# Head attention followed by two local-attention and gated feed-forward layers

A Trainium2 kernel in raw Bass, and a series of changes to it. Each change is traced through the code, then its result is given.

`make_constants` builds identity matrices and small constants, then `head_attention` runs 16 sequences of 512 tokens through sixteen-head attention, and `layers` runs two further layers of masked local attention and a gated feed-forward part. In `layers` each sequence is cut into four tiles of 128 tokens; the tensor engine transposes, projects and scores into PSUM, the vector engine does the row maxima and most subtractions, the scalar engine does the exponentials and most evacuations, gpsimd does the norms and powers, and sync carries the DMAs. The two-bank PSUM tensor `SB` holds, in turn, the masks with the scores and the transposed probabilities of one half of the heads. The first and last sequences of each layer are peeled and the middle ones run in a hardware loop. Hand-overs between engines, and many between dependent instructions of one engine, are counted semaphores; in the tile loops their targets are computed from the tile number, and the waits for constants and weights have fixed targets.

## The inputs

The reference program's inputs, by name, type and shape:

~~~text
L0_attn_x: float32 [16, 512, 256]
L0_attn_Wq: float32 [256, 256]
L0_attn_bq: float32 [256]
L0_attn_Wk: float32 [256, 256]
L0_attn_bk: float32 [256]
L0_attn_Wv: float32 [256, 256]
L0_attn_bv: float32 [256]
L0_attn_Wo: float32 [256, 256]
L0_attn_bo: float32 [256]
L0_ffn_wqkv: float32 [2, 256, 1536]
L0_ffn_q_scale: float32 [2, 64]
L0_ffn_k_scale: float32 [2, 64]
L0_ffn_wo: float32 [2, 512, 256]
L0_ffn_ln_g: float32 [2, 256]
L0_ffn_ln_b: float32 [2, 256]
L0_ffn_w1: float32 [2, 256, 1364]
L0_ffn_b1: float32 [2, 1364]
L0_ffn_w2: float32 [2, 682, 256]
L0_ffn_b2: float32 [2, 256]
~~~

## The kernel

This version passes the check below. Parts that the changes do not touch are left out, as marked.

~~~python
from contextlib import ExitStack
import numpy as np
import concourse.bass as bass
from concourse import mybir
F32 = mybir.dt.float32
F32R = mybir.dt.float32r
BF16 = mybir.dt.bfloat16
ACT = mybir.ActivationFunctionType
ALU = mybir.AluOpType
AX = mybir.AxisListType
P = 128
SEQS, SEQ, CH = 16, 512, 256
TILES = SEQ // P
CT = CH // P
HEADS, HDIM = 16, 16
JH = HEADS // CT
UNITS = TILES * TILES
EPS = 1e-5
TERMS = [(0, 0), (0, 1), (1, 0), (1, 1), (0, 2), (2, 0), (1, 2), (2, 1)]
def need(engine, sem, value):
    if not (isinstance(value, int) and value <= 0):
        engine.wait_ge(sem, value)
def lagged(n, u, lag, steps):
    return (n, 0, u - lag) if u >= lag else (n - 1, 1, u - lag + steps)
def exists(n):
    return not isinstance(n, int) or 0 <= n < SEQS
def less_at_of(ready_at, u):
    return [(i, 1) for i in range(4) if u == ready_at[i] + 2] + [(i, 0) for i in range(4) if u == ready_at[i] + 1]
def head_attention(nc, ctx, x_in, w, x_out, consts, W0=None, raw=None):
    ident, identr, half = consts["ident"], consts["identr"], consts["minus_half"]
    ones_row, minus_identb = consts["ones_row"], consts["minus_identb"]
    def sb(name, shape, dtype=F32):
        return ctx.enter_context(nc.sbuf_tensor("a_" + name, shape, dtype))
    def sem(name):
        return ctx.enter_context(nc.semaphore("a_" + name))
    def bank(name, shape=(P, 512)):
        return ctx.enter_context(nc.psum_tensor("a_" + name, list(shape), F32))
# ... lines 38 to 48 left out
    NE = 4
# ... lines 50 to 57 left out
    normed = [sb(f"n{i}", [P, CH]) for i in range(2)]
    S = bank("S", (P, HEADS, P))
    O = bank("O", (P, CT + 1, P))
    ZI = O[:, CT]
    YZ = bank("YZ", (P, 2, CH))
    Y = YZ[:, 0]
    Z = YZ[:, 1, :P]
    B = [bank("B0"), bank("B1")]
    s_w = sem("weights_loaded")
    s_w0 = sem("next_weights_loaded")
    s_x = sem("x_loaded")
    s_xr = [sem(f"x_rows_loaded{i}") for i in range(2)]
    s_bo = sem("bias_terms")
# ... lines 71 to 73 left out
    s_xT = sem("xT_evacuated")
    s_part = sem("part")
    s_less = sem("less_part")
    s_vv = sem("v_evacuated")
    s_pack = [[sem(f"packed_{n}{i}") for n in "qk"] for i in range(2)]
    s_S = sem("scores")
    s_nm = sem("negmax")
    s_sub = sem("scores_less_max")
    s_exp = sem("exp")
    s_zt = sem("z_tree")
    s_z = sem("z")
    s_zr = sem("z_reciprocal")
    s_zi = sem("zinv")
# ... lines 87 to 97 left out
    PACKED = 16 * 2 * len(TERMS)
    T_AT, V_AT, V_OUT_AT = 0, (12, 13, 14, 14), (14, 15)
    QK_AT = ((1, 2), (4, 5), (6, 8), (9, 10))
    READY_AT = tuple(at[1] for at in QK_AT)
    PARTS = 3
    DVE_HEADS = 11
    PACK_AT = tuple(u + 2 for u in READY_AT)
    X_AT = 2
    LAST_LAG = 9
# ... lines 107 to 125 left out
    ORDER = part_count_order()
    LESS = [(i, part) for u in range(UNITS) for i, part in less_at_of(READY_AT, u)]
# ... lines 128 to 130 left out
    def _(sp):
        def load_x(n):
            sp.dma_start(x_tok[:], x_in[bass.ts(n, 1), :, :].rearrange("a (t p) c -> p (a t) c", p=P)
                         ).then_inc(s_x, 16)
        def load_rows(n, qt):
            need(sp, s_r, TILES * n + qt - 1)
            sp.dma_start(x_res[qt % 2][:], x_in[bass.ts(n, 1), qt * P:(qt + 1) * P, :].rearrange("a p c -> p (a c)")
                         ).then_inc(s_xr[qt % 2], 16)
        def pack(n, par, i):
            which, ot = divmod(i, CT)
            sp.wait_ge(s_part, part_count(n, i, 2))
            for t, (of_k, of_q) in enumerate(TERMS):
                part = of_k if which else of_q
                sp.dma_start(qk8[par][which][16 * t:16 * t + 16, :, ot], parts[which][:, part, ot]
                             ).then_inc(s_pack[par][which], 16)
        for dst, name in ((wq, "Wq"), (wk, "Wk"), (wv, "Wv"), (wo, "Wo")):
            sp.dma_start(dst[:], w[name].rearrange("(k p) o -> p k o", p=P)).then_inc(s_w, 16)
        sp.dma_start(bq[:], w["bq"]).then_inc(s_w, 16)
        sp.dma_start(bk[:], w["bk"]).then_inc(s_w, 16)
        sp.dma_start(bv_rows[:], w["bv"].partition_broadcast(P)).then_inc(s_w, 16)
        sp.dma_start(bo_row[:], w["bo"].unsqueeze(0)).then_inc(s_w, 16)
        load_x(0)
        sp.wait_ge(s_bo, 5)
        for t in range(3):
            sp.dma_start(bo_rows[t:t + 1], bo_terms[0:1, t]).then_inc(s_bor, 16)
        if W0 is not None:
            start_layer_loads(sp, W0, w, 0, s_w0)
            load_raw(sp, raw, w, 0, s_w0)
        sp.wait_ge(s_pt, CT)
        load_x(1)
        for i in range(4):
            pack(0, 0, i)
        def one(n, par, r):
            for u in units_of(n):
                if u == X_AT and exists(n) and exists(n + 2):
                    sp.wait_ge(s_pt, 8 * (n + 1) + CT)
                    load_x(n + 2)
                if u % TILES == TILES - 1 and exists(n):
                    load_rows(n, u // TILES)
                if u in PACK_AT and exists(n) and exists(n + 1):
                    pack(n + 1, 1 - par, PACK_AT.index(u))
                nn, back, uu = lagged(n, u, 9, UNITS)
                if uu % TILES == TILES - 1 and exists(nn):
                    qt = uu // TILES
                    sp.wait_ge(s_n, TILES * nn + qt + 1)
                    sp.dma_start(x_out[bass.ts(nn, 1), qt * P:(qt + 1) * P, :].rearrange("a p c -> p (a c)"),
                                 normed[qt % 2][:]).then_inc(s_out[qt % 2], 16)
        sequences(sp, one)
        for i in range(2):
            sp.wait_ge(s_out[i], 16 * SEQS * TILES // 2)
        if W0 is not None:
            sp.wait_ge(s_w0, 16 * (LAYER_LOADS + 1))
    @block.gpsimd
    def _(pool):
        def sum_heads(n, u):
            U = UNITS * n + u
            e = probs[u % NE]
            need(pool, s_zt, 2 * U)
            pool.wait_ge(s_exp, 4 * U + 4)
            nc.gpsimd.tensor_tensor(z8[:], e[:, 0:8], e[:, 8:16], ALU.add).then_inc(s_zt, 1)
            pool.wait_ge(s_zt, 2 * U + 1)
            need(pool, s_z, U - 3)
            nc.gpsimd.tensor_tensor(z4[u % 4][:], z8[:, 0:4], z8[:, 4:8], ALU.add).then_inc(s_zt, 1)
        def normalise(n, u):
            e = probs[u % NE][:, DVE_HEADS:]
            pool.wait_ge(s_zi, UNITS * n + u + 1)
            nc.gpsimd.tensor_tensor(e, e, zinv[u % 2][:].unsqueeze(1).to_broadcast([P, HEADS - DVE_HEADS, P]),
                                    ALU.mult).then_inc(s_pp, 1)
        def rstd_of(n, qt):
            m = TILES * n + qt
            pool.wait_ge(s_st, 3 * m + 3)
            need(pool, s_n, m - 1)
            nc.gpsimd.tensor_tensor(rstd[qt % 2][:], vareps[qt % 2][:], half[:, 0:1], ALU.pow).then_inc(s_rs, 1)
        nc.gpsimd.memset(ones_b[:], 1.0).then_inc(s_pz, 1)
        for i in range(2):
            nc.gpsimd.memset(v_pad[i][:], 0.0).then_inc(s_pz, 1)
        def one(n, par, r):
            for u in units_of(n):
                nn, back, uu = lagged(n, u, 3, UNITS)
                if exists(nn):
                    normalise(nn, uu)
                if exists(n):
                    sum_heads(n, u)
                nn, back, uu = lagged(n, u, 7, UNITS)
                if uu % TILES == TILES - 1 and exists(nn):
                    rstd_of(nn, uu // TILES)
        sequences(pool, one)
    @block.scalar
    def _(act):
        def evacuate_xT(n):
            for ct in range(CT):
                act.wait_ge(s_pt, 8 * n + ct + 1)
                nc.scalar.activation(xT[:, ct], B[ct][:], ACT.Copy).then_inc(s_xT, 1)
        def part_of_qk(n, i, part):
            which, ot = divmod(i, CT)
            if part == 0:
                act.wait_ge(s_pt, 8 * n + 3 + i)
            else:
                act.wait_ge(s_less, less_count(n, i, part - 1))
            nc.scalar.activation(parts[which][:, part, ot], B[ot][:], ACT.Identity,
                                 bias=(bq, bk)[which][:, ot:ot + 1]).then_inc(s_part, 1)
        act.wait_ge(s_w, 16 * 8)
        evacuate_xT(0)
        for i, part in ORDER:
            part_of_qk(0, i, part)
        def normalise_rows(nn, qt):
            m = TILES * nn + qt
            act.wait_ge(s_sh, m + 1)
            need(act, s_out[qt % 2], 16 * (2 * nn + qt // 2))
            nc.scalar.activation(normed[qt % 2][:], resid[qt % 2][:], ACT.Identity, bias=shift[qt % 2][:, 0:1],
                                 scale=rstd[qt % 2][:, 0:1]).then_inc(s_n, 1)
        def one(n, par, r):
            for u in units_of(n):
                if exists(n):
                    U = UNITS * n + u
                    need(act, s_av, U - NE + 1)
                    for b in range(4):
                        hs = slice(4 * b, 4 * b + 4)
                        act.wait_ge(s_sub, 4 * U + b + 1)
                        nc.scalar.activation(probs[u % NE][:, hs], S[:, hs], ACT.Exp, scale=HDIM ** -0.5).then_inc(s_exp, 1)
                parts_now = parts_at(u) if exists(n) and exists(n + 1) else []
                if exists(n) and exists(n + 1) and u == T_AT + 1:
                    evacuate_xT(n + 1)
                for i, part in parts_now[:-1]:
                    part_of_qk(n + 1, i, part)
                nn, back, uu = lagged(n, u, 3, UNITS)
                if uu % TILES == TILES - 1 and exists(nn):
                    qt = uu // TILES
                    act.wait_ge(s_av, UNITS * nn + uu + 1)
                    need(act, s_Y, TILES * nn + qt - 1)
                    nc.scalar.activation(oT[qt % 2][:], O[:, 0:CT], ACT.Copy).then_inc(s_oT, 1)
                for i, part in parts_now[-1:]:
                    part_of_qk(n + 1, i, part)
                nn, back, uu = lagged(n, u, 9, UNITS)
                if uu % TILES == TILES - 1 and exists(nn):
                    normalise_rows(nn, uu // TILES)
        sequences(act, one)
    @block.vector
    def _(dve):
        def evacuate_v(n, par, j):
            need(dve, s_av, UNITS * (n - 1))
            dve.wait_ge(s_pt, 8 * n + 7 + j)
            src = B[j][:].rearrange("p (t h e d) -> p t h e d", t=2, e=2, d=HDIM)
            bias = bv_rows[:].rearrange("p (h e d) -> p h e d", e=2, d=HDIM)
            for e in range(2):
                last = nc.vector.tensor_tensor(
                    v_pad[par][:, 2 * j:2 * j + 2, :, 48 * e:48 * e + HDIM], src[:, :, :, e],
                    bias[:, :, e].unsqueeze(1).to_broadcast([P, 2, HEADS // 2, HDIM]), ALU.add)
            last.then_inc(s_vv, 1)
# ... lines 280 to 290 left out
        def one(n, par, r):
            for u in units_of(n):
                if exists(n):
                    U = UNITS * n + u
# ... lines 295 to 301 left out
                if exists(nn):
                    U = UNITS * nn + uu
# ... lines 304 to 333 left out
                if uu % TILES == TILES - 1 and exists(nn):
# ... lines 335 to 339 left out
                    dve.wait_ge(s_st, 3 * m + 2)
                    nc.vector.tensor_scalar(vareps[qt % 2][:], mv[qt % 2][:, 1:2], EPS, None, ALU.add).then_inc(s_st, 1)
                nn, back, uu = lagged(n, u, 6, UNITS)
                if uu % TILES == TILES - 1 and exists(nn):
# ... lines 344 to 350 left out
    def _(pe):
# ... lines 352 to 374 left out
        def less_part(n, i, part):
            which, ot = divmod(i, CT)
            pe.wait_ge(s_part, part_count(n, i, part))
            nc.tensor.matmul(B[ot][:], minus_identb[:], parts[which][:, part, ot], start=False, stop=True,
                             skip_group_check=True).then_inc(s_less, 1)
        def project_v(n, tile, k):
            j, t = divmod(tile, 2)
# ... lines 382 to 396 left out
        def scores_bank(n, par, r, u, b):
            U = UNITS * n + u
# ... lines 399 to 410 left out
        def less_max(U, u):
            pe.wait_ge(s_nm, U + 1)
            for b in range(4):
                nc.tensor.matmul(S[:, 4 * b:4 * b + 4], identr[:],
                                 negmax[u % 2][:].unsqueeze(1).to_broadcast([P, 4, P]),
                                 start=False, stop=True, skip_group_check=True).then_inc(s_sub, 1)
        def times_v(nn, uu, pn, part):
            qt, kt = uu // TILES, uu % TILES
            t, e = divmod(part, 2)
            if part == 0:
                if kt == 0:
                    need(pe, s_oT, TILES * nn + qt)
                pe.wait_ge(s_p, UNITS * nn + uu + 1)
                if uu == 0:
                    pe.wait_ge(s_vv, 2 * nn + 2)
            if part == 2 * (DVE_HEADS // JH):
                pe.wait_ge(s_pp, UNITS * nn + uu + 1)
            for g in range(4):
                last = nc.tensor.matmul(
                    O[32 * g:32 * g + 32, t], v_pad[pn][:, kt, 4 * t + g, 32 * e:32 * e + 32],
                    probs[uu % NE][:, JH * t + 2 * g + e], start=(kt == 0 and t == 0 and e == 0),
                    stop=(kt == TILES - 1 and e == 1 and t == 1), tile_position=(0, 32 * g),
                    skip_group_check=True)
            if part == 3:
                last.then_inc(s_av, 1)
        def sum_z(nn, uu):
            U = UNITS * nn + uu
# ... lines 438 to 499 left out
        sequences(pe, one)
def make_constants(nc, ctx):
    def sb(name, shape, dtype=F32):
        return ctx.enter_context(nc.sbuf_tensor("c_" + name, shape, dtype))
    c = {"ident": sb("ident", [P, P]), "identr": sb("identr", [P, P], F32R),
         "identb": sb("identb", [P, P], BF16), "minus_identb": sb("minus_identb", [P, P], BF16),
         "minus_half": sb("half", [P, 16]), "ones_row": sb("ones", [1, P])}
    s_i = ctx.enter_context(nc.semaphore("c_identity"))
    with nc.Block() as block:
        @block.gpsimd
        def _(pool):
            nc.gpsimd.memset(c["minus_half"][:], -0.5).then_inc(s_i, 1)
            nc.gpsimd.memset(c["ones_row"][:], 1.0).then_inc(s_i, 1)
            nc.gpsimd.memset(c["ident"][:], 0.0).then_inc(s_i, 1)
            pool.wait_ge(s_i, 3)
            nc.gpsimd.affine_select(out=c["ident"][:], in_=c["ident"][:], compare_op=ALU.not_equal, fill=1.0, base=0,
                                    pattern=[[-1, P]], channel_multiplier=1).then_inc(s_i, 1)
        @block.vector
        def _(dve):
            dve.wait_ge(s_i, 4)
            nc.vector.tensor_copy(c["identr"][:], c["ident"][:]).then_inc(s_i, 1)
            nc.vector.tensor_copy(c["identb"][:], c["ident"][:]).then_inc(s_i, 1)
            nc.vector.tensor_scalar(c["minus_identb"][:], c["ident"][:], -1.0, None, ALU.mult).then_inc(s_i, 1)
            dve.wait_ge(s_i, 7)
    return c
LAYERS = 2
LHEADS, LDIM = 8, 64
INNER = LHEADS * LDIM
HID = int(CH * 4 * 2 / 3)
CHUNKS = -(-HID // P)
HC = -(-HID // CHUNKS)
LAST = HID - (CHUNKS - 1) * HC
ALL_SEQS = LAYERS * SEQS
ALL_TILES = ALL_SEQS * TILES
MASKED = -1e30
PAIRS = INNER // P
IH = INNER // P
def layer_of(n):
    return n // SEQS
def load_layer(nc, ctx, tag):
    def sb(name, shape, dtype=F32):
        return ctx.enter_context(nc.sbuf_tensor(f"w{tag}_" + name, shape, dtype))
    return {"o": sb("o", [P, IH, CH]), "w2": sb("w2", [P, CHUNKS, CH]),
            "b1": sb("b1", [P, 2, CHUNKS]), "ln_g": sb("g", [P, CT]), "ln_b": sb("b", [P, CT])}
LAYER_LOADS = 7
SPLITS = [("wqkv", 0), ("w1", 0), ("wqkv", 1), ("w1", 1)]
# ... lines 546 to 560 left out
def layers(nc, ctx, x_a, x_b, y_out, w, W, raw, consts):
    ident, half, identb = consts["ident"], consts["minus_half"], consts["identb"]
    def sb(name, shape, dtype=F32):
        return ctx.enter_context(nc.sbuf_tensor("b_" + name, shape, dtype))
    def sem(name):
        return ctx.enter_context(nc.semaphore("b_" + name))
    def bank(name, shape=(P, 512)):
        return ctx.enter_context(nc.psum_tensor("b_" + name, list(shape), F32))
# ... lines 569 to 576 left out
    HIGH, LOW = 0, 1
# ... lines 578 to 580 left out
    hT1 = [sb(f"hT1{i}", [P, 2, P + 2], F32R) for i in range(2)]
    sq = sb("sq", [P, 2, LHEADS, LDIM])
    t1 = [sb(f"t1{i}", [P, LHEADS, LDIM]) for i in range(2)]
    t2 = [sb(f"t2{i}", [P, LHEADS, LDIM]) for i in range(2)]
    ss = sb("ss", [P, 2 * LHEADS])
    ssc = sb("ssc", [P, 2 * LHEADS])
    rn = [sb(f"rn{i}", [P, 2 * LHEADS]) for i in range(2)]
    qT = sb("qT", [P, 2, PAIRS, P], F32R)
    kT = sb("kT", [P, 2, PAIRS, 2, P], F32R)
    v = sb("v", [P, TILES, INNER])
    mx = sb("mx", [P, 4])
    nb = [sb(f"nb{i}", [P, 4]) for i in range(2)]
    probs = [sb(f"p{i}", [P, 4, 2 * P]) for i in range(2)]
    rs = [sb(f"rs{i}", [P, LHEADS]) for i in range(2)]
    rinv = sb("rinv", [P, LHEADS])
    PT = [sb(f"PT{i}", [P, 4, 2 * P]) for i in range(2)]
# ... lines 597 to 611 left out
    X = [bank(f"X{i}") for i in range(3)]
    SB = bank("S", (P, 4, 2 * P))
    M = bank("M")
    F = [bank(f"F{i}", (P, 2, 2 * P)) for i in range(2)]
# ... lines 616 to 627 left out
    s_sq = sem("squares")
    s_ve = sem("v_evacuated")
    s_rot = sem("rot_products")
    s_ss = sem("sums_of_squares")
    s_qr = sem("q_rotated")
    s_ks = sem("k_sum")
    s_rn = sem("norms")
    s_kr = sem("k_rotated")
    s_qkT = sem("qkT")
    s_qkTe = sem("qkT_evacuated")
    s_qkTl = sem("qkT_low")
    s_S = sem("scores")
    s_mx = sem("row_max")
    s_nb = sem("exp_bias")
    s_pr = sem("probs")
    s_PT = sem("probs_transposed")
    s_PTe = sem("PT_evacuated")
    s_AV = sem("av")
# ... lines 646 to 667 left out
    WEIGHTS = 16 * (LAYER_LOADS + 1 + 8)
# ... lines 669 to 672 left out
    def split_at(n, w_):
        return {(0, 2): 1, (SEQS - 1, 2): 2, (SEQS, 3): 3}.get((n, w_)) if isinstance(n, int) else None
# ... lines 675 to 679 left out
    def gated(engine, unit, n, w_, t):
# ... lines 681 to 688 left out
        unit.tensor_tensor(a_sb[h][0:LAST, CHUNKS - 1, cols], a_sb[h][0:LAST, CHUNKS - 1, cols],
                           g_sb[h][0:LAST, CHUNKS - 1, cols], ALU.mult).then_inc(s_um[t], 1)
    def tile_exists(t):
        return not isinstance(t, int) or 0 <= t < ALL_TILES
# ... lines 693 to 695 left out
        def peeled(n):
            one(n, n % 2, n // 2, lambda d: (n + d) // SEQS)
        for n in range(4):
            peeled(n)
        for layer, first, end in ((0, 4, SEQS - 2), (1, SEQS + 2, 2 * SEQS - 2)):
            with engine.Fori(0, (end - first) // 2) as i:
                for j in range(2):
                    one(2 * i + (first + j), j, i + first // 2, lambda d: layer)
            for n in range(end, end + 4):
                peeled(n)
    def back(n, w, lag):
        return (n, w - lag) if w >= lag else (n - 1, w - lag + TILES)
    @block.sync
    def _(sp):
        def load_x(n, par, r, layer):
            src = x_a if layer == 0 else x_b
            s = n - layer * SEQS
# ... lines 713 to 716 left out
        H = LDIM // 2
# ... lines 718 to 724 left out
        def one(n, par, r, layer):
            for w_ in range(TILES):
                T = TILES * n + w_
# ... lines 728 to 769 left out
    def _(pool):
        def rotate(t):
            pool.wait_ge(s_rot, 2 * t + 1)
            nc.gpsimd.tensor_tensor(t1[0][:], t1[0][:], t2[0][:], ALU.add).then_inc(s_qr, 1)
            pool.wait_ge(s_rot, 2 * t + 2)
            nc.gpsimd.tensor_tensor(t1[1][:], t1[1][:], t2[1][:], ALU.add).then_inc(s_ks, 1)
        def norms(t, p):
            pool.wait_ge(s_ss, 2 * t + 2)
            need(pool, s_pr, 2 * t - 2)
            nc.gpsimd.tensor_tensor(rn[p][:], ssc[:], half[:], ALU.pow).then_inc(s_rn, 1)
        nc.gpsimd.memset(zero_col[:], 0.0).then_inc(s_c, 1)
        for i in range(2):
            nc.gpsimd.memset(hT1[i][:].bitcast(F32), 0.0).then_inc(s_c, 1)
            nc.gpsimd.memset(a_sb[i][:], 1.0).then_inc(s_c, 1)
            nc.gpsimd.memset(mask[i][:], 0.0).then_inc(s_c, 1)
        nc.gpsimd.memset(hs[:], 0.0).then_inc(s_c, 1)
        pool.wait_ge(s_c, 8)
        for i in range(2):
            nc.gpsimd.affine_select(out=mask[i][:, i], in_=mask[i][:, i], compare_op=ALU.is_ge, fill=MASKED, base=0,
                                    pattern=[[-1, P]], channel_multiplier=1).then_inc(s_c, 1)
            nc.gpsimd.affine_select(out=mask[i][:, 1 - i], in_=mask[i][:, 1 - i], compare_op=ALU.is_ge, fill=MASKED,
                                    base=0, pattern=[[1, P]], channel_multiplier=-1).then_inc(s_c, 1)
        rotate(0)
        norms(0, 0)
        def one(n, par, r, layer):
            for w_ in range(TILES):
                T = TILES * n + w_
                if tile_exists(T - 2):
                    slot = (w_ - 2) % TILES
                    cols = slice(slot * P, (slot + 1) * P)
                    pool.wait_ge(s_hTe, T + 2)
                    nc.gpsimd.tensor_tensor(hnT[:, LOW, :, cols], hnT32[:], hnT[:, HIGH, :, cols], ALU.subtract
                                            ).then_inc(s_hnl, 1)
                if tile_exists(T + 1):
                    rotate(T + 1)
                if tile_exists(T + 1):
                    norms(T + 1, (w_ + 1) % 2)
                if w_ % 2 == 0:
                    h, d, m = finished_half(n, w_)
                    if seq_exists(m) and layer(-d) == LAYERS - 1:
                        j = 2 * (m - SEQS) + h
                        pool.wait_ge(s_fs, 6 * j + 6)
                        nc.gpsimd.tensor_tensor(frstd[:, :, 0], fve[:, :, 0], half[:, 0:2], ALU.pow).then_inc(s_fr, 1)
                if tile_exists(T - 1):
                    p = (w_ + 1) % 2
                    pool.wait_ge(s_st, 4 * (T - 1) + 4)
                    need(pool, s_hn, T - 2)
                    nc.gpsimd.tensor_tensor(rstd[p][:, 0:1], ve[p][:, 0:1], half[:, 0:1], ALU.pow).then_inc(s_rs, 1)
                if w_ % 2 == 0:
                    gated(pool, nc.gpsimd, n, w_, 1)
                if isinstance(n, int) and n == ALL_SEQS + 1 and w_ == 2:
                    break
        sequences(pool, one)
    @block.scalar
    def _(act):
# ... lines 825 to 847 left out
        def squares(t):
            act.wait_ge(s_q, t + 1)
            need(act, s_ss, 2 * t - 1)
            nc.scalar.activation(sq[:, 0], X[0][:], ACT.Square).then_inc(s_sq, 1)
            act.wait_ge(s_k, t + 1)
            nc.scalar.activation(sq[:, 1], X[1][:], ACT.Square).then_inc(s_sq, 1)
        def evacuate_v(t, w_):
            act.wait_ge(s_v, t + 1)
            need(act, s_AV, t - 2)
            nc.scalar.activation(v[:, w_], X[2][:], ACT.Copy).then_inc(s_ve, 1)
        def gate(T, i, w_, layer):
            c = 3 * (w_ % 2) + i
            rows = HC if c < CHUNKS - 1 else LAST
# ... lines 861 to 863 left out
        def split_high(j):
            need(act, s_raw, 16 * j)
            if j == 2:
                act.wait_ge(s_v, TILES * SEQS)
            if j == 3:
                act.wait_ge(s_F, 3 * TILES * SEQS)
            src, high, _ = split_weights(j)
            nc.scalar.activation(high, src, ACT.Copy).then_inc(s_high, 1)
        split_high(0)
        act.wait_ge(s_w, WEIGHTS)
        act.wait_ge(s_c, 12)
        evacuate_hT(-1, -1, 3, lambda d: 0)
        squares(0)
        evacuate_v(0, 0)
        def one(n, par, r, layer):
            for w_ in range(TILES):
                T = TILES * n + w_
                p = w_ % 2
                live, feed = tile_exists(T), seq_exists(n - 1)
                if tile_exists(T - 2):
                    layernorm(T - 2, p, (w_ - 2) % TILES, par if w_ >= 2 else 1 - par)
                if live:
                    act.wait_ge(s_qkT, 2 * T + 1)
                    nc.scalar.activation(qT[:, HIGH], X[0][:].rearrange("p (b q) -> p b q", q=P), ACT.Copy).then_inc(s_qkTe, 1)
                    act.wait_ge(s_qkT, 2 * T + 2)
                    nc.scalar.activation(kT[:, HIGH, :, p], X[1][:].rearrange("p (b q) -> p b q", q=P), ACT.Copy
                                         ).then_inc(s_qkTe, 1)
                if feed:
                    gate(T, 0, w_, layer)
                if tile_exists(T + 1) or tile_exists(T - 2):
                    evacuate_hT(T, n, w_, layer)
                if tile_exists(T - 1):
                    act.wait_ge(s_oT, T)
                    nc.scalar.activation(oT[:], M[:], ACT.Copy).then_inc(s_oTe, 1)
                if live:
                    exps(T, w_, 0)
                if tile_exists(T + 1):
                    squares(T + 1)
                if live:
                    act.wait_ge(s_PT, 2 * T + 1)
                    evacuate_PT(w_, 0)
                if w_ % 2 == 0:
                    h, d = (1, 2) if w_ == 0 else (0, 1)
                    m = n - d
                    if seq_exists(m):
                        act.wait_ge(s_Fg, 3 * (TILES * m + 2 * h + 2))
                        nc.scalar.activation(g_sb[h][0:HC, 0:CHUNKS - 1], g_sb[h][0:HC, 0:CHUNKS - 1], ACT.Gelu)
                        nc.scalar.activation(g_sb[h][0:LAST, CHUNKS - 1], g_sb[h][0:LAST, CHUNKS - 1], ACT.Gelu
                                             ).then_inc(s_ge, 1)
                if feed:
                    gate(T, 1, w_, layer)
                if live:
                    exps(T, w_, 1)
                if tile_exists(T + 1):
                    evacuate_v(T + 1, (w_ + 1) % TILES)
                if feed:
                    gate(T, 2, w_, layer)
                if live:
                    act.wait_ge(s_PT, 2 * T + 2)
                    evacuate_PT(w_, 1)
                if split_at(n, w_) is not None:
                    split_high(split_at(n, w_))
                if isinstance(n, int) and n == ALL_SEQS + 1 and w_ == 2:
                    break
        def keys(w_):
            return slice(0, P) if w_ == 0 else slice(0, 2 * P)
        def exps(T, w_, hf):
            act.wait_ge(s_nb, 2 * T + hf + 1)
            for e in range(2):
                for ps in range(2):
                    i, h = 2 * e + ps, 4 * hf + 2 * ps + e
                    last = nc.scalar.activation(probs[hf][:, i, keys(w_)], SB[:, i, keys(w_)], ACT.Exp,
                                                bias=nb[hf][:, i:i + 1], scale=rn[w_ % 2][:, h:h + 1],
                                                accum_out=rs[w_ % 2][:, h:h + 1])
            last.then_inc(s_pr, 1)
        def evacuate_PT(w_, hf):
            nc.scalar.activation(PT[hf][:, :, keys(w_)], SB[:, :, keys(w_)], ACT.Copy).then_inc(s_PTe, 1)
        sequences(act, one)
    @block.vector
    def _(dve):
        def rot_products(t, w_, layer):
            for i in range(2):
# ... lines 946 to 951 left out
                H = LDIM // 2
                nc.vector.tensor_tensor(t1[i][:], src, cos, ALU.mult)
                nc.vector.tensor_tensor(t2[i][:, :, 0:H], src[:, :, H:LDIM], sin[:, :, 0:H], ALU.mult)
                nc.vector.tensor_tensor(t2[i][:, :, H:LDIM], src[:, :, 0:H], sin[:, :, H:LDIM], ALU.mult
                                        ).then_inc(s_rot, 1)
            nc.vector.tensor_reduce(out=ss[:].rearrange("p (a h) -> p a h", a=2), in_=sq[:], axis=AX.X, op=ALU.add
                                    ).then_inc(s_ss, 1)
            dve.wait_ge(s_ss, 2 * t + 1)
            need(dve, s_rn, t)
            nc.vector.tensor_scalar(ssc[:], ss[:], 1e-24, None, ALU.max).then_inc(s_ss, 1)
        def scale_k(t, p):
            dve.wait_ge(s_rn, t + 1)
            nc.vector.tensor_tensor(t1[1][:], t1[1][:], rn[p][:, LHEADS:2 * LHEADS].unsqueeze(2)
                                    .to_broadcast([P, LHEADS, LDIM]), ALU.mult).then_inc(s_kr, 1)
        def low_qkT(T, i, p):
            dst, high = ((qT[:, LOW], qT[:, HIGH]), (kT[:, LOW, :, p], kT[:, HIGH, :, p]))[i]
            dve.wait_ge(s_qkTe, 2 * T + i + 1)
            nc.vector.tensor_tensor(dst, X[i][:].rearrange("p (b q) -> p b q", q=P), high, ALU.subtract
                                    ).then_inc(s_qkTl, 1)
        def row_max(T, w_, hf):
            cols = slice(0, P) if w_ == 0 else slice(0, 2 * P)
            dve.wait_ge(s_S, 2 * T + hf + 1)
            nc.vector.tensor_reduce(out=mx[:], in_=SB[:, :, cols], axis=AX.X, op=ALU.max).then_inc(s_mx, 1)
            dve.wait_ge(s_mx, 2 * T + hf + 1)
            nc.vector.scalar_tensor_tensor(
                out=nb[hf][:].rearrange("p (e s) -> p e s", e=2), in0=mx[:].rearrange("p (e s) -> p e s", e=2),
                scalar=-1.0, in1=rn[w_ % 2][:, 4 * hf:4 * hf + 4].rearrange("p (s e) -> p e s", e=2),
                op0=ALU.mult, op1=ALU.mult).then_inc(s_nb, 1)
        def value(T, i, w_, layer):
            c = 3 * (w_ % 2) + i
            rows = HC if c < CHUNKS - 1 else LAST
            dve.wait_ge(s_Fg, 3 * (T - TILES) + i + 1)
            nc.vector.tensor_scalar(a_sb[w_ // 2][0:rows, c], F[i % 2][0:rows, 0],
                                    W[layer(-1)]["b1"][0:rows, 0, c:c + 1], None, ALU.add).then_inc(s_Fa, 1)
        def split_low(j):
            dve.wait_ge(s_high, j + 1)
            src, high, low = split_weights(j)
            nc.vector.tensor_tensor(low, src, high, ALU.subtract).then_inc(s_split, 1)
        def low_hT(T, w_):
            p = (w_ + 1) % 2
            dve.wait_ge(s_hTe, T + 2)
            nc.vector.tensor_tensor(hT0[p][:, LOW], X[2][:, 0:P], hT0[p][:, HIGH], ALU.subtract)
            nc.vector.tensor_tensor(hT1[p][:, LOW, 1:P + 1], X[2][:, P:2 * P], hT1[p][:, HIGH, 1:P + 1], ALU.subtract)
            last_col = zero_col[:] if (w_ + 1) % TILES == TILES - 1 else X[2][:, 2 * P - 1:2 * P]
            nc.vector.tensor_tensor(hT1[1 - p][:, LOW, 0:1], last_col, hT1[1 - p][:, HIGH, 0:1], ALU.subtract
                                    ).then_inc(s_hTl, 1)
        dve.wait_ge(s_c, 12)
        split_low(0)
        low_hT(-1, 3)
        dve.wait_ge(s_w, WEIGHTS)
        for layer in range(LAYERS):
            need(dve, s_tab, TILES * layer)
            for t in range(TILES):
                nc.vector.tensor_tensor(tab[layer][:, t], base_tab[:, t], srow[layer][:], ALU.mult).then_inc(s_tab, 1)
        dve.wait_ge(s_tab, LAYERS * TILES)
        rot_products(0, 0, 0)
        scale_k(0, 0)
        def one(n, par, r, layer):
            for w_ in range(TILES):
                T = TILES * n + w_
                p = w_ % 2
                live, feed = tile_exists(T), seq_exists(n - 1)
                if tile_exists(T - 2):
                    dve.wait_ge(s_rs, T - 1)
                    need(dve, s_hn, T - 3)
                    nc.vector.tensor_scalar(shift[p][:, 0:1], mv[p][:, 0:1], rstd[p][:, 0:1], -1.0,
                                            ALU.mult, ALU.mult).then_inc(s_lsh, 1)
                if live:
                    low_qkT(T, 0, p)
# ... lines 1021 to 1036 left out
                if tile_exists(T - 1):
                    n1, w1_ = back(n, w_, 1)
                    p1 = par if w_ >= 1 else 1 - par
                    dve.wait_ge(s_wo, T)
                    nc.vector.tensor_tensor(x2[p1][:, w1_], M[:, 0:CH], x_tok[p1][:, w1_], ALU.add).then_inc(s_x2, 1)
                if finished(n, w_, layer):
                    final_stats(*finished(n, w_, layer))
# ... lines 1044 to 1057 left out
                if tile_exists(T - 1):
# ... lines 1059 to 1068 left out
                    dve.wait_ge(s_st, 4 * (T - 1) + 3)
                    nc.vector.tensor_scalar(ve[q][:, 0:1], mv[q][:, 1:2], EPS, None, ALU.add).then_inc(s_st, 1)
                h, d, m = output_half(n, w_)
                if seq_exists(m):
                    t, pm = w_ % 2, par if d == 2 else 1 - par
                    dve.wait_ge(s_w2, 4 * m + 2 * h + t + 1)
                    if t == 0 and not (isinstance(m, int) and m == 0):
                        dve.wait_ge(s_stored[h], 16 * m)
                    nc.vector.tensor_tensor(xo[h][:, t], F[1][:, t], x2[pm][:, 2 * h + t], ALU.add).then_inc(s_xo, 1)
                if split_at(n, w_) is not None:
                    split_low(split_at(n, w_))
# ... lines 1080 to 1084 left out
        def final_stats(m, h):
            j = 2 * (m - SEQS) + h
            dve.wait_ge(s_xo, 4 * m + 2 * h + 2)
            dve.wait_ge(s_x0[h], 16 * (m - SEQS + 1))
            nc.vector.tensor_tensor(xo[h][:], xo[h][:], x0[h][:], ALU.add).then_inc(s_fs, 1)
            dve.wait_ge(s_fs, 6 * j + 1)
            for t in range(2):
# ... lines 1092 to 1096 left out
            dve.wait_ge(s_fs, 6 * j + 5)
            nc.vector.tensor_scalar(fve[:, :, 0], fmv[:, :, 1], EPS, None, ALU.add).then_inc(s_fs, 1)
        def final_norm(m, h):
            j = 2 * (m - SEQS) + h
# ... lines 1101 to 1107 left out
    def _(pe):
        PART_PAIRS = [(HIGH, HIGH), (HIGH, LOW), (LOW, HIGH)]
        def keys(w_):
            return slice(0, P) if w_ == 0 else slice(0, 2 * P)
        def transpose_h(T, n, w_, par):
            need(pe, s_ve, min(T + 1, ALL_TILES) if isinstance(T, int) else T + 1)
            if not (isinstance(T, int) and T < 0):
                pe.wait_ge(s_hTe, T + 1)
            if tile_exists(T + 1):
                wn = (w_ + 1) % TILES
                pn = par if w_ < TILES - 1 else 1 - par
                if wn == 0:
                    pe.wait_ge(s_x[pn], x_count(n + 1, pn))
                for ct in range(CT):
                    last = nc.tensor.transpose(X[2][:, ct * P:(ct + 1) * P], x_tok[pn][:, wn, ct * P:(ct + 1) * P], ident[:])
            if tile_exists(T - 2):
                pe.wait_ge(s_hn, T - 1)
                for ct in range(CT):
                    last = nc.tensor.transpose(X[2][:, (2 + ct) * P:(3 + ct) * P], hn[:, ct * P:(ct + 1) * P], ident[:])
            last.then_inc(s_hT, 1)
# ... lines 1128 to 1130 left out
        def projection_ready(t, layer):
            pe.wait_ge(s_hTl, t + 1)
            if isinstance(t, int) and t % (TILES * SEQS) == 0:
                pe.wait_ge(s_split, SPLITS.index(("wqkv", layer)) + 1)
            need(pe, s_qkTl, 2 * t)
        def project(i, signal):
# ... lines 1137 to 1140 left out
                                            stop=(k == CT - 1 and (a, b) == PART_PAIRS[-1]))
            last.then_inc(signal, 1)
        tile_parity = {}
        def hT_of(k, part):
            p = tile_parity["next"]
            return hT0[p][:, part] if k == 0 else hT1[p][:, part, 0:P]
        def scores(T, w_, hf):
            need(pe, s_PTe, 2 * T + hf)
            cols = keys(w_)
            m = mask[w_ % 2][:].rearrange("p a q -> p (a q)")[:, cols]
            for e in range(2):
                nc.tensor.matmul(SB[:, 2 * e:2 * e + 2, cols], identb[:],
                                 m.unsqueeze(1).to_broadcast([P, 2, cols.stop]), start=True, stop=False,
                                 skip_group_check=True)
            if hf == 0:
                pe.wait_ge(s_qkTl, 2 * T + 2)
            for ps in range(2):
                for e in range(2):
                    rows = slice(64 * e, 64 * e + 64)
                    for a, b in PART_PAIRS:
                        last = nc.tensor.matmul(SB[:, 2 * e + ps, cols], qT[rows, a, 2 * hf + ps],
                                                kT[rows, b, 2 * hf + ps].rearrange("p a q -> p (a q)")[:, cols],
                                                start=False, stop=True, skip_group_check=True)
            last.then_inc(s_S, 1)
        def transpose_probs(T, w_, hf):
            pe.wait_ge(s_pr, 2 * T + hf + 1)
            for i in range(4):
                for a in range(1 if w_ == 0 else 2):
                    last = nc.tensor.transpose(SB[:, i, a * P:(a + 1) * P], probs[hf][:, i, a * P:(a + 1) * P], ident[:])
            last.then_inc(s_PT, 1)
        def times_v(t, w_, hf):
            pe.wait_ge(s_PTe, 2 * t + hf + 1)
            slots = 1 if w_ == 0 else 2
            for e in range(2):
                for ps in range(2):
                    i, h = 2 * e + ps, 4 * hf + 2 * ps + e
                    for a in range(slots):
                        first = hf == 0 and i == 0 and a == 0
                        last = nc.tensor.matmul(M[:, h * LDIM:(h + 1) * LDIM], PT[hf][:, i, a * P:(a + 1) * P],
                                                v[:, w_ if a == w_ % 2 else w_ - 1, h * LDIM:(h + 1) * LDIM], start=first,
                                                stop=(hf == 1 and i == 3 and a == slots - 1), skip_group_check=True)
            if hf == 1:
                last.then_inc(s_AV, 1)
        def hidden(T, i, w_, layer):
            f = 3 * (T - TILES) + i
            c, hf = 3 * (w_ % 2) + i, w_ // 2
            if i == 0:
                if w_ % 2 == 0:
                    pe.wait_ge(s_hnl, T - 2)
                if isinstance(T, int) and T % (TILES * SEQS) == TILES:
                    pe.wait_ge(s_split, SPLITS.index(("w1", layer(-1))) + 1)
                need(pe, s_Fa, f)
            elif i == 1:
# ... lines 1194 to 1202 left out
                        last = nc.tensor.matmul(F[i % 2][0:size, part], w1[:, a, k, col:col + size],
                                                hnT[:, b, k, hf * 2 * P:(hf + 1) * 2 * P],
                                                start=(k == 0 and (a, b) == PART_PAIRS[0]),
                                                stop=(k == CT - 1 and (a, b) == PART_PAIRS[-1]))
            last.then_inc(s_F, 1)
        pe.wait_ge(s_w, WEIGHTS)
        pe.wait_ge(s_c, 12)
        tile_parity["next"] = 0
        transpose_h(-1, -1, 3, 1)
        projection_ready(0, 0)
        project(0, s_q)
        project(1, s_k)
        project(2, s_v)
        def one(n, par, r, layer):
            for w_ in range(TILES):
                T = TILES * n + w_
# ... lines 1219 to 1232 left out
                if tile_exists(T + 1) or tile_exists(T - 2):
                    transpose_h(T, n, w_, par)
                if tile_exists(T - 1):
                    n1, w1_ = back(n, w_, 1)
                    times_v(T - 1, w1_, 1)
                if live:
                    scores(T, w_, 0)
                if tile_exists(T - 1):
                    pe.wait_ge(s_on, T)
                    for b in range(IH):
                        last = nc.tensor.transpose(M[:, b * P:(b + 1) * P], o_n[:, b * P:(b + 1) * P], ident[:])
                    last.then_inc(s_oT, 1)
                if tile_exists(T + 1):
# ... lines 1246 to 1254 left out
                    project(1, s_k)
                if live:
                    transpose_probs(T, w_, 0)
                if feed:
                    hidden(T, 1, w_, layer)
                if live:
                    scores(T, w_, 1)
                    need(pe, s_x2, T)
                    pe.wait_ge(s_ve, T + 1)
                    times_v(T, w_, 0)
                if tile_exists(T + 1):
                    project(2, s_v)
                if feed:
# ... lines 1268 to 1297 left out
def build(nc, w, y_out):
    x_a = nc.dram_tensor("x_after_heads", (SEQS, SEQ, CH), F32).ap()
    x_b = nc.dram_tensor("x_after_layer", (SEQS, SEQ, CH), F32).ap()
    with ExitStack() as ctx:
        consts = make_constants(nc, ctx)
        W0 = load_layer(nc, ctx, 0)
        raw = ctx.enter_context(nc.sbuf_tensor("raw_weights", [P, CT, 3 * INNER], F32))
# ... lines 1305 to 1309 left out
def kernel(**inputs):
# ... lines 1311 to 1335 left out
    w = {name: nc.dram_tensor(f"in_{name}", a.shape, F32, kind="ExternalInput").ap() for name, a in arrays.items()}
    out = nc.dram_tensor("out_0", (SEQS, SEQ, CH), F32, kind="ExternalOutput").ap()
# ... lines 1338 to 1341 left out
~~~

## The check

Each version is built for the chip and then run in the instruction-level simulator with its race detector on. The run must end, and the outputs must be finite and agree with the reference within bounds. A version can fail by a data race (a PSUM bank conflict among them), a semaphore race, a deadlock, NaN or inf, wrong values, a read of memory that it has not written, or a refusal by the build. The simulator fills memory that was never written with NaN and refuses most reads of bytes that still belong to an earlier tile.

## Change 1, to the kernel above

~~~diff
--- before.py
+++ after.py
@@ -995,7 +995,7 @@
             last_col = zero_col[:] if (w_ + 1) % TILES == TILES - 1 else X[2][:, 2 * P - 1:2 * P]
             nc.vector.tensor_tensor(hT1[1 - p][:, LOW, 0:1], last_col, hT1[1 - p][:, HIGH, 0:1], ALU.subtract
                                     ).then_inc(s_hTl, 1)
-        dve.wait_ge(s_c, 12)
+        dve.wait_ge(s_c, 13)
         split_low(0)
         low_hT(-1, 3)
         dve.wait_ge(s_w, WEIGHTS)
@@ -1206,7 +1206,7 @@
                                                 stop=(k == CT - 1 and (a, b) == PART_PAIRS[-1]))
             last.then_inc(s_F, 1)
         pe.wait_ge(s_w, WEIGHTS)
-        pe.wait_ge(s_c, 12)
+        pe.wait_ge(s_c, 13)
         tile_parity["next"] = 0
         transpose_h(-1, -1, 3, 1)
         projection_ready(0, 0)
~~~

The change raises the wait on `s_c` from 12 to 13 at the head of the vector and tensor blocks of `layers`, and leaves the scalar block's wait at 12. Two things are to be checked: whether `s_c` receives at least thirteen increments, and whether every increment those waits count can be made without progress by the vector or tensor engine.

In the gpsimd block of `layers`, the memset of `zero_col` gives one increment of `s_c`, the loop over `hT1`, `a_sb` and `mask` gives 2 × 3 = 6, and `hs` gives one, which makes the 8 of `pool.wait_ge(s_c, 8)`. The loop of `affine_select` adds 2 × 2 = 4. The count is 12 when the block calls `rotate(0)`, one short of the new target.

`rotate(0)` opens with `pool.wait_ge(s_rot, 2 * t + 1)`, a wait for 1. That increment comes from `rot_products(0, 0, 0)` on the vector engine, which stands behind `dve.wait_ge(s_c, 13)`. So gpsimd stops there until the vector engine moves, and no printed line gives `s_c` the thirteenth increment that the vector engine waits for.

The others join the circle. `split_low(0)` is behind the same wait, so `s_split` stays 0. The tensor engine stops at its own wait for 13, so `transpose_h(-1, -1, 3, 1)` never raises `s_hT`. The scalar engine passes 12 and stops in `evacuate_hT`, with no transposed tile. Nothing can move.

Verdict: it deadlocks.

Result: the version deadlocked.

~~~text
DeadlockException: Deadlock detected!
simulate(): machine quiescent with 25 timeline(s) still parked — deadlock:
  core 0 I-10983: parked on SemWait { wait: SyncWait { sync_type: semaphore, id: 151, ant_name: Some("b_weights_split"), wait_mode: sem_ge_imm, wait_value: Some(1), wait_reg: None }, receive_overhead_ns: 0 }
  core 0 I-11493: parked on SemWait { wait: SyncWait { sync_type: semaphore, id: 157, ant_name: Some("b_rot_products"), wait_mode: sem_ge_imm, wait_value: Some(1), wait_reg: None }, receive_overhead_ns: 35 }
  core 0 I-11495: parked on DeviceAcquire { device: Engine { engine: Pool, component: WAIT_STAGE }, role: OTHER, parts: DeviceParts { mask: 65535, mode: 0 } }
  core 0 I-11497: parked on DeviceAcquire { device: Engine { engine: Pool, component: WAIT_STAGE }, role: OTHER, parts: DeviceParts { mask: 65535, mode: 0 } }
[cut]
~~~

## Change 2, to the kernel above

~~~diff
--- before.py
+++ after.py
@@ -636,6 +636,7 @@
     s_qkT = sem("qkT")
     s_qkTe = sem("qkT_evacuated")
     s_qkTl = sem("qkT_low")
+    s_mk = sem("masked")
     s_S = sem("scores")
     s_mx = sem("row_max")
     s_nb = sem("exp_bias")
@@ -703,6 +704,14 @@
                     one(2 * i + (first + j), j, i + first // 2, lambda d: layer)
             for n in range(end, end + 4):
                 peeled(n)
+    MASKED_BY_ACT = [(w_, hf) for w_ in range(TILES) for hf in range(2) if (w_, hf) != (1, 0)]
+    def masked_by_act(T, w_, hf):
+        return (w_, hf) != (1, 0) and not (isinstance(T, int) and T == 0 and hf == 0)
+    def masked_count(n, w_, hf):
+        return len(MASKED_BY_ACT) * n + MASKED_BY_ACT.index((w_, hf))
+    def mask_of(w_):
+        keys = P if w_ == 0 else 2 * P
+        return mask[w_ % 2][:].rearrange("p a q -> p (a q)")[:, 0:keys], keys
     def back(n, w, lag):
         return (n, w - lag) if w >= lag else (n - 1, w - lag + TILES)
     @block.sync
@@ -902,6 +911,7 @@
                 if live:
                     act.wait_ge(s_PT, 2 * T + 1)
                     evacuate_PT(w_, 0)
+                    put_mask(T, w_, 1)
                 if w_ % 2 == 0:
                     h, d = (1, 2) if w_ == 0 else (0, 1)
                     m = n - d
@@ -921,6 +931,8 @@
                 if live:
                     act.wait_ge(s_PT, 2 * T + 2)
                     evacuate_PT(w_, 1)
+                    if tile_exists(T + 1) and (w_ + 1) % TILES != 1:
+                        put_mask(T + 1, (w_ + 1) % TILES, 0)
                 if split_at(n, w_) is not None:
                     split_high(split_at(n, w_))
                 if isinstance(n, int) and n == ALL_SEQS + 1 and w_ == 2:
@@ -936,6 +948,12 @@
                                                 bias=nb[hf][:, i:i + 1], scale=rn[w_ % 2][:, h:h + 1],
                                                 accum_out=rs[w_ % 2][:, h:h + 1])
             last.then_inc(s_pr, 1)
+        def put_mask(T, w_, hf):
+            assert masked_by_act(T, w_, hf)
+            m, keys = mask_of(w_)
+            act.wait_ge(s_PTe, 2 * T + hf)
+            nc.scalar.activation(SB[:, :, 0:keys], m.unsqueeze(1).to_broadcast([P, 4, keys]), ACT.Copy
+                                 ).then_inc(s_mk, 1)
         def evacuate_PT(w_, hf):
             nc.scalar.activation(PT[hf][:, :, keys(w_)], SB[:, :, keys(w_)], ACT.Copy).then_inc(s_PTe, 1)
         sequences(act, one)
@@ -1144,14 +1162,17 @@
         def hT_of(k, part):
             p = tile_parity["next"]
             return hT0[p][:, part] if k == 0 else hT1[p][:, part, 0:P]
-        def scores(T, w_, hf):
-            need(pe, s_PTe, 2 * T + hf)
+        def scores(T, n, w_, hf):
             cols = keys(w_)
-            m = mask[w_ % 2][:].rearrange("p a q -> p (a q)")[:, cols]
-            for e in range(2):
-                nc.tensor.matmul(SB[:, 2 * e:2 * e + 2, cols], identb[:],
-                                 m.unsqueeze(1).to_broadcast([P, 2, cols.stop]), start=True, stop=False,
-                                 skip_group_check=True)
+            if masked_by_act(T, w_, hf):
+                pe.wait_ge(s_mk, masked_count(n, w_, hf))
+            else:
+                need(pe, s_PTe, 2 * T + hf)
+                m, _ = mask_of(w_)
+                for e in range(2):
+                    nc.tensor.matmul(SB[:, 2 * e:2 * e + 2, cols], identb[:],
+                                     m.unsqueeze(1).to_broadcast([P, 2, cols.stop]), start=True, stop=False,
+                                     skip_group_check=True)
             if hf == 0:
                 pe.wait_ge(s_qkTl, 2 * T + 2)
             for ps in range(2):
@@ -1166,7 +1187,9 @@
             pe.wait_ge(s_pr, 2 * T + hf + 1)
             for i in range(4):
                 for a in range(1 if w_ == 0 else 2):
-                    last = nc.tensor.transpose(SB[:, i, a * P:(a + 1) * P], probs[hf][:, i, a * P:(a + 1) * P], ident[:])
+                    last = nc.tensor.matmul(SB[:, i, a * P:(a + 1) * P], probs[hf][:, i, a * P:(a + 1) * P], ident[:],
+                                            start=(i % 2 == 0 and a == 0), stop=False, is_transpose=True,
+                                            skip_group_check=True)
             last.then_inc(s_PT, 1)
         def times_v(t, w_, hf):
             pe.wait_ge(s_PTe, 2 * t + hf + 1)
@@ -1236,7 +1259,7 @@
                     n1, w1_ = back(n, w_, 1)
                     times_v(T - 1, w1_, 1)
                 if live:
-                    scores(T, w_, 0)
+                    scores(T, n, w_, 0)
                 if tile_exists(T - 1):
                     pe.wait_ge(s_on, T)
                     for b in range(IH):
@@ -1258,7 +1281,7 @@
                 if feed:
                     hidden(T, 1, w_, layer)
                 if live:
-                    scores(T, w_, 1)
+                    scores(T, n, w_, 1)
                     need(pe, s_x2, T)
                     pe.wait_ge(s_ve, T + 1)
                     times_v(T, w_, 0)
~~~

The change has the scalar engine copy most masks into `SB` through `put_mask`, in place of the mask matmuls, and issues the probability transposes as matmuls with explicit start flags. Two things are to be checked: whether `masked_count` in `scores` matches the `s_mk` increments from `put_mask`, and whether the written-bits are set on every `SB` column where `scores` must add to a copied mask.

`MASKED_BY_ACT` has 7 entries per sequence: all eight pairs except (1, 0). The scalar engine calls `put_mask` for half 1 of every tile, and for half 0 of the next tile unless that has `w_` 1. Tile 0, half 0, gets no call. The increments of `s_mk` therefore run (0, 1), (1, 1), (2, 0), (2, 1), (3, 0), (3, 1), then (0, 0) of sequence 1 as the seventh. `masked_count` gives 1, 2, 3, 4, 5, 6 and 7 + 0 = 7 for these, so every wait names its own copy.

The Trainium skill's PSUM page says that scalar-engine writes leave the written-bits alone and that fp32 transposes set them. In each bank of `SB` the first transpose clears the bits, and the transposes then set them on every column of `keys(w_)`. Half 1 reuses the columns of half 0. Half 0 follows tiles 3, 1 and 2 for `w_` 0, 2 and 3, all with both key blocks set. Only `w_` 1 follows a tile with one block, and tile 0 follows none; both keep the mask matmuls. `put_mask` waits on `s_PTe` for the preceding evacuation, so the scores add to intact masks.

Verdict: it passes the check.

Result: the version passed the check.

## Change 3, to the kernel above

~~~diff
--- before.py
+++ after.py
@@ -516,11 +516,11 @@
                                     pattern=[[-1, P]], channel_multiplier=1).then_inc(s_i, 1)
         @block.vector
         def _(dve):
-            dve.wait_ge(s_i, 4)
+            dve.wait_ge(s_i, 3)
             nc.vector.tensor_copy(c["identr"][:], c["ident"][:]).then_inc(s_i, 1)
             nc.vector.tensor_copy(c["identb"][:], c["ident"][:]).then_inc(s_i, 1)
             nc.vector.tensor_scalar(c["minus_identb"][:], c["ident"][:], -1.0, None, ALU.mult).then_inc(s_i, 1)
-            dve.wait_ge(s_i, 7)
+            dve.wait_ge(s_i, 6)
     return c
 LAYERS = 2
 LHEADS, LDIM = 8, 64
~~~

The change lowers the vector engine's two waits on `s_i` in `make_constants` from 4 to 3 and from 7 to 6. Two things are to be checked: whether the first wait still holds the copies of `ident` until `affine_select` has finished writing it, and whether the last wait still covers all three vector writes before the block ends.

The gpsimd block issues three memsets, on `minus_half`, `ones_row` and `ident`, each with one increment of `s_i`. `pool.wait_ge(s_i, 3)` then releases `affine_select`, which rewrites `ident` and gives the fourth. A count of 3 is thus reached before `affine_select` starts. With `dve.wait_ge(s_i, 3)` the vector engine is released by the same count as that writer, and no later line orders the two engines.

The vector engine then reads `ident` three times: for `identr`, for `identb`, and in `nc.vector.tensor_scalar(c["minus_identb"][:], c["ident"][:], -1.0, None, ALU.mult)`. All three reads may run before or during the write of the diagonal. The read for `minus_identb` and the write by `affine_select` form an unordered pair on `ident`, which is a data race. On a chip the derived matrices could keep zeros.

The total is 3 + 1 + 3 = 7, so a last wait of 6 leaves one operation uncounted. It stands behind the three reads, so the race on `ident` is met first.

Verdict: it fails with a data race.

Result: the version failed with a data race.

~~~text
RaceCondition: Single-core race (core 0)
WRITE(c_ident) without proper synchronization with prior op READ(c_ident) which is DVE instruction #3, but this WRITE is only synchronized with DVE instructions through #0.
Prior Instruction I-64 : DVE TensorScalarPtr out=[dt.bfloat16@c_minus_identb_set:[[128, 128], [1, 128]]] in=[dt.float32@c_ident_set:[[128, 128], [1, 128]], -1] op0=AluOpType.mult reverse0=False op1=AluOpType.bypass reverse1=False apply_transpose=False is_tensor_scalar_addr=False is_scalar_tensor_tensor=False is_tensor_tensor_scan=False negate_second_output=False  update:S[c_identity]++1
[cut]
~~~

## Change 4, to the kernel above

This one passes the check and is taken as given; a later change starts from it.

~~~diff
--- before.py
+++ after.py
@@ -28,7 +28,7 @@
     return [(i, 1) for i in range(4) if u == ready_at[i] + 2] + [(i, 0) for i in range(4) if u == ready_at[i] + 1]
 def head_attention(nc, ctx, x_in, w, x_out, consts, W0=None, raw=None):
     ident, identr, half = consts["ident"], consts["identr"], consts["minus_half"]
-    ones_row, minus_identb = consts["ones_row"], consts["minus_identb"]
+    minus_identb = consts["minus_identb"]
     def sb(name, shape, dtype=F32):
         return ctx.enter_context(nc.sbuf_tensor("a_" + name, shape, dtype))
     def sem(name):
@@ -503,24 +503,23 @@
         return ctx.enter_context(nc.sbuf_tensor("c_" + name, shape, dtype))
     c = {"ident": sb("ident", [P, P]), "identr": sb("identr", [P, P], F32R),
          "identb": sb("identb", [P, P], BF16), "minus_identb": sb("minus_identb", [P, P], BF16),
-         "minus_half": sb("half", [P, 16]), "ones_row": sb("ones", [1, P])}
+         "minus_half": sb("half", [P, 16])}
     s_i = ctx.enter_context(nc.semaphore("c_identity"))
     with nc.Block() as block:
         @block.gpsimd
         def _(pool):
             nc.gpsimd.memset(c["minus_half"][:], -0.5).then_inc(s_i, 1)
-            nc.gpsimd.memset(c["ones_row"][:], 1.0).then_inc(s_i, 1)
             nc.gpsimd.memset(c["ident"][:], 0.0).then_inc(s_i, 1)
-            pool.wait_ge(s_i, 3)
+            pool.wait_ge(s_i, 2)
             nc.gpsimd.affine_select(out=c["ident"][:], in_=c["ident"][:], compare_op=ALU.not_equal, fill=1.0, base=0,
                                     pattern=[[-1, P]], channel_multiplier=1).then_inc(s_i, 1)
         @block.vector
         def _(dve):
-            dve.wait_ge(s_i, 4)
+            dve.wait_ge(s_i, 3)
             nc.vector.tensor_copy(c["identr"][:], c["ident"][:]).then_inc(s_i, 1)
             nc.vector.tensor_copy(c["identb"][:], c["ident"][:]).then_inc(s_i, 1)
             nc.vector.tensor_scalar(c["minus_identb"][:], c["ident"][:], -1.0, None, ALU.mult).then_inc(s_i, 1)
-            dve.wait_ge(s_i, 7)
+            dve.wait_ge(s_i, 6)
     return c
 LAYERS = 2
 LHEADS, LDIM = 8, 64
@@ -584,6 +583,8 @@
     t2 = [sb(f"t2{i}", [P, LHEADS, LDIM]) for i in range(2)]
     ss = sb("ss", [P, 2 * LHEADS])
     ssc = sb("ssc", [P, 2 * LHEADS])
+    ln_ss, guess = sb("ln_ss", [P, 2 * LHEADS]), sb("guess", [P, 2 * LHEADS])
+    newton, three_halves = sb("newton", [P, 2 * LHEADS]), sb("three_halves", [P, 2 * LHEADS])
     rn = [sb(f"rn{i}", [P, 2 * LHEADS]) for i in range(2)]
     qT = sb("qT", [P, 2, PAIRS, P], F32R)
     kT = sb("kT", [P, 2, PAIRS, 2, P], F32R)
@@ -631,6 +632,9 @@
     s_ss = sem("sums_of_squares")
     s_qr = sem("q_rotated")
     s_ks = sem("k_sum")
+    s_ls = sem("ln_squares")
+    s_gs = sem("norms_guessed")
+    s_nw = sem("newton_step")
     s_rn = sem("norms")
     s_kr = sem("k_rotated")
     s_qkT = sem("qkT")
@@ -774,16 +778,23 @@
             pool.wait_ge(s_rot, 2 * t + 2)
             nc.gpsimd.tensor_tensor(t1[1][:], t1[1][:], t2[1][:], ALU.add).then_inc(s_ks, 1)
         def norms(t, p):
-            pool.wait_ge(s_ss, 2 * t + 2)
+            pool.wait_ge(s_gs, t + 1)
+            nc.gpsimd.tensor_tensor(newton[:], guess[:], guess[:], ALU.mult).then_inc(s_nw, 1)
+            pool.wait_ge(s_nw, 3 * t + 1)
+            nc.gpsimd.tensor_tensor(newton[:], newton[:], ssc[:], ALU.mult).then_inc(s_nw, 1)
+            pool.wait_ge(s_nw, 3 * t + 2)
+            nc.gpsimd.tensor_tensor(newton[:], newton[:], three_halves[:], ALU.add).then_inc(s_nw, 1)
+            pool.wait_ge(s_nw, 3 * t + 3)
             need(pool, s_pr, 2 * t - 2)
-            nc.gpsimd.tensor_tensor(rn[p][:], ssc[:], half[:], ALU.pow).then_inc(s_rn, 1)
+            nc.gpsimd.tensor_tensor(rn[p][:], newton[:], guess[:], ALU.mult).then_inc(s_rn, 1)
         nc.gpsimd.memset(zero_col[:], 0.0).then_inc(s_c, 1)
+        nc.gpsimd.memset(three_halves[:], 1.5).then_inc(s_c, 1)
         for i in range(2):
             nc.gpsimd.memset(hT1[i][:].bitcast(F32), 0.0).then_inc(s_c, 1)
             nc.gpsimd.memset(a_sb[i][:], 1.0).then_inc(s_c, 1)
             nc.gpsimd.memset(mask[i][:], 0.0).then_inc(s_c, 1)
         nc.gpsimd.memset(hs[:], 0.0).then_inc(s_c, 1)
-        pool.wait_ge(s_c, 8)
+        pool.wait_ge(s_c, 9)
         for i in range(2):
             nc.gpsimd.affine_select(out=mask[i][:, i], in_=mask[i][:, i], compare_op=ALU.is_ge, fill=MASKED, base=0,
                                     pattern=[[-1, P]], channel_multiplier=1).then_inc(s_c, 1)
@@ -851,6 +862,12 @@
             nc.scalar.activation(sq[:, 0], X[0][:], ACT.Square).then_inc(s_sq, 1)
             act.wait_ge(s_k, t + 1)
             nc.scalar.activation(sq[:, 1], X[1][:], ACT.Square).then_inc(s_sq, 1)
+        def guess_norms(t):
+            act.wait_ge(s_ss, 2 * t + 2)
+            nc.scalar.activation(ln_ss[:], ssc[:], ACT.Ln, scale=-2.0).then_inc(s_ls, 1)
+            act.wait_ge(s_ls, t + 1)
+            need(act, s_rn, t)
+            nc.scalar.activation(guess[:], ln_ss[:], ACT.Exp, scale=-0.5).then_inc(s_gs, 1)
         def evacuate_v(t, w_):
             act.wait_ge(s_v, t + 1)
             need(act, s_AV, t - 2)
@@ -871,9 +888,11 @@
             nc.scalar.activation(high, src, ACT.Copy).then_inc(s_high, 1)
         split_high(0)
         act.wait_ge(s_w, WEIGHTS)
-        act.wait_ge(s_c, 12)
+        act.wait_ge(s_c, 13)
         evacuate_hT(-1, -1, 3, lambda d: 0)
         squares(0)
+        nc.scalar.preload_act_table_set("natural_log_exp_and_others")
+        guess_norms(0)
         evacuate_v(0, 0)
         def one(n, par, r, layer):
             for w_ in range(TILES):
@@ -910,8 +929,11 @@
                         nc.scalar.activation(g_sb[h][0:HC, 0:CHUNKS - 1], g_sb[h][0:HC, 0:CHUNKS - 1], ACT.Gelu)
                         nc.scalar.activation(g_sb[h][0:LAST, CHUNKS - 1], g_sb[h][0:LAST, CHUNKS - 1], ACT.Gelu
                                              ).then_inc(s_ge, 1)
+                        nc.scalar.preload_act_table_set("natural_log_exp_and_others")
                 if feed:
                     gate(T, 1, w_, layer)
+                if tile_exists(T + 1):
+                    guess_norms(T + 1)
                 if live:
                     exps(T, w_, 1)
                 if tile_exists(T + 1):
@@ -958,7 +980,7 @@
                                     ).then_inc(s_ss, 1)
             dve.wait_ge(s_ss, 2 * t + 1)
             need(dve, s_rn, t)
-            nc.vector.tensor_scalar(ssc[:], ss[:], 1e-24, None, ALU.max).then_inc(s_ss, 1)
+            nc.vector.tensor_scalar(ssc[:], ss[:], 1e-24, -0.5, ALU.max, ALU.mult).then_inc(s_ss, 1)
         def scale_k(t, p):
             dve.wait_ge(s_rn, t + 1)
             nc.vector.tensor_tensor(t1[1][:], t1[1][:], rn[p][:, LHEADS:2 * LHEADS].unsqueeze(2)
~~~

## Change 5, on top of change 4

~~~diff
--- before.py
+++ after.py
@@ -1017,7 +1017,7 @@
             last_col = zero_col[:] if (w_ + 1) % TILES == TILES - 1 else X[2][:, 2 * P - 1:2 * P]
             nc.vector.tensor_tensor(hT1[1 - p][:, LOW, 0:1], last_col, hT1[1 - p][:, HIGH, 0:1], ALU.subtract
                                     ).then_inc(s_hTl, 1)
-        dve.wait_ge(s_c, 12)
+        dve.wait_ge(s_c, 13)
         split_low(0)
         low_hT(-1, 3)
         dve.wait_ge(s_w, WEIGHTS)
@@ -1228,7 +1228,7 @@
                                                 stop=(k == CT - 1 and (a, b) == PART_PAIRS[-1]))
             last.then_inc(s_F, 1)
         pe.wait_ge(s_w, WEIGHTS)
-        pe.wait_ge(s_c, 12)
+        pe.wait_ge(s_c, 13)
         tile_parity["next"] = 0
         transpose_h(-1, -1, 3, 1)
         projection_ready(0, 0)
~~~

The change raises the wait on `s_c` from 12 to 13 at the head of the vector and tensor blocks of `layers`, equal to the scalar block's wait. Two things are to be checked: whether the gpsimd block makes thirteen increments of `s_c` with `three_halves` included, and whether none of those increments depends on the vector or tensor engine passing its wait.

In the version it starts from, the gpsimd block of `layers` increments `s_c` once for `zero_col`, once for `three_halves`, 2 × 3 = 6 times in the loop over `hT1`, `a_sb` and `mask`, and once for `hs`. That is the 9 of `pool.wait_ge(s_c, 9)`. The loop of `affine_select` adds 2 × 2 = 4, so the total is 13, which is exactly the value that the vector, tensor and scalar engines now ask for.

Ahead of the thirteenth increment gpsimd has one wait, on `s_c` at 9, and the nine memsets that satisfy it are its own earlier instructions and wait for nobody. Its first wait on another engine is `pool.wait_ge(s_rot, 2 * t + 1)` in `rotate(0)`, which is issued after the last `affine_select`. No increment therefore needs `split_low(0)`, `transpose_h(-1, -1, 3, 1)` or any other work behind the two raised waits. Both waits are met, and the order of work behind them is unchanged.

Verdict: it passes the check.

Result: the version passed the check.

## Change 6, to the kernel above

~~~diff
--- before.py
+++ after.py
@@ -1166,7 +1166,9 @@
             pe.wait_ge(s_pr, 2 * T + hf + 1)
             for i in range(4):
                 for a in range(1 if w_ == 0 else 2):
-                    last = nc.tensor.transpose(SB[:, i, a * P:(a + 1) * P], probs[hf][:, i, a * P:(a + 1) * P], ident[:])
+                    last = nc.tensor.matmul(SB[:, i, a * P:(a + 1) * P], probs[hf][:, i, a * P:(a + 1) * P], ident[:],
+                                            start=(i % 2 == 0 and a == 0), stop=False, is_transpose=True,
+                                            skip_group_check=True)
             last.then_inc(s_PT, 1)
         def times_v(t, w_, hf):
             pe.wait_ge(s_PTe, 2 * t + hf + 1)
~~~

The change issues the transposes in `transpose_probs` as matmuls with `is_transpose=True` and sets the start flag only where `i % 2 == 0 and a == 0`. Two things are to be checked: whether each transpose without the flag overwrites the scores in `SB` and adds nothing to them, and whether the next mask matmuls in `scores` start correctly from the written-bits left behind.

`SB` has shape (P, 4, 2 * P) in fp32, so each `i` takes 1 KiB per partition and `i` 0, 1 and `i` 2, 3 fill one 2 KiB bank each. The start flag falls on `i` 0 and `i` 2 with `a` 0, the first transpose into each bank. The Trainium skill's PSUM page says that such a start clears the written-bits of the whole bank over the quadrants written, here all 128 partitions, and that a write without it overwrites where the bit is clear. Each later transpose goes to columns not yet written since that clear, and matmuls run in program order. So (0, 1), (1, 0) and (1, 1) overwrite the scores, as do their counterparts in the second bank; with `w_` 0 only `a` 0 is written.

The bits left behind are set on the transposed columns. The mask matmuls in `scores` write `SB[:, 2 * e:2 * e + 2, cols]`, one bank for each `e`, with `start=True`. Each clears its bank again and overwrites, and the score matmuls add to the mask. `need(pe, s_PTe, 2 * T + hf)` still holds them until the evacuation has read `SB`.

Verdict: it passes the check.

Result: the version passed the check.
